# A change to a kernel

A Trainium2 kernel in raw Bass. Each change is traced through the code before it is run; then its result is given, and at the end why.

## The inputs

From the reference program:

~~~python
kernel_name = 'mk_gps_d2_gnn_r32_91c959'
~~~

The reference program's inputs, by name, type and shape:

~~~text
x: float32 [625, 256]
src: int32 [20625]
dst: int32 [20625]
edge_type_8: int32 [20625]
edge_weight1: float32 [20625, 1]
L0_gnn_basis: float32 [4, 256, 256]
L0_gnn_comp: float32 [8, 4]
L0_gnn_loop_weight: float32 [256, 256]
L0_gnn_bias_param: float32 [256]
L0_mix_Wq: float32 [256, 256]
L0_mix_bq: float32 [256]
L0_mix_Wk: float32 [256, 256]
L0_mix_bk: float32 [256]
L0_mix_Wv: float32 [256, 256]
L0_mix_bv: float32 [256]
L0_mix_Wo: float32 [256, 256]
L0_mix_bo: float32 [256]
L0_mix_W1: float32 [256, 1024]
L0_mix_b1: float32 [1024]
L0_mix_W2: float32 [1024, 256]
L0_mix_b2: float32 [256]
L0_mix_ln1_g: float32 [256]
L0_mix_ln1_b: float32 [256]
L0_mix_ln2_g: float32 [256]
L0_mix_ln2_b: float32 [256]
L0_ffn_Wr: float32 [256, 8]
L0_ffn_br: float32 [8]
L0_ffn_ln_g: float32 [8, 256]
L0_ffn_ln_b: float32 [8, 256]
L0_ffn_W1: float32 [8, 256, 1024]
L0_ffn_b1: float32 [8, 1024]
L0_ffn_W2: float32 [8, 1024, 256]
L0_ffn_b2: float32 [8, 256]
L1_gnn_W_bases: float32 [256, 128]
L1_gnn_W_comb: float32 [256, 96]
L1_gnn_b_comb: float32 [96]
L1_gnn_conv_bias: float32 [256]
L1_gnn_gn_weight: float32 [256]
L1_gnn_gn_bias: float32 [256]
L1_gnn_gn_mean_scale: float32 [256]
L1_mix_W_qk: float32 [2, 256, 256]
L1_mix_b_qk: float32 [2, 256]
L1_mix_W_v: float32 [256, 256]
L1_mix_b_v: float32 [256]
L1_mix_gamma: float32 [256]
L1_mix_beta: float32 [256]
L1_ffn_Wr: float32 [256, 64]
L1_ffn_br: float32 [64]
L1_ffn_W1: float32 [64, 256, 512]
L1_ffn_b1: float32 [64, 512]
L1_ffn_W2: float32 [64, 512, 256]
L1_ffn_b2: float32 [64, 256]
~~~

## The kernel

This version passes the check below. Parts that the changes do not touch are left out, as marked.

~~~python
from contextlib import ExitStack
import concourse.bass as bass
from concourse import mybir
F32 = mybir.dt.float32
BF16 = mybir.dt.bfloat16
I32 = mybir.dt.int32
U32 = mybir.dt.uint32
F16 = mybir.dt.float16
ALU = mybir.AluOpType
ACT = mybir.ActivationFunctionType
AX = mybir.AxisListType
N = 625
TP = 125
NT = N // TP
D = 256
KD = D // 128
NP = N + 1
HN = NP // 2
E = 20625
EP = 125
EC = E // EP
R0 = 8
NB0 = 4
DFF = 1024
E0, H0 = 8, 1024
E1, H1 = 64, 512
DB = 128
NH, NK, FH = 8, 12, 32
CAP = 64
NBLK = E0 + (2 * N - E0) // 128
NFULL = 14
SPARE = E1 * CAP
GC = 3
EG = EC // GC
WIN = 16
NW = -(-N // WIN)
NPAD = NW * WIN
KC = 3 * NB0 + 1
# ... lines 39 to 44 stand in the diff
NMB = -(-E // MB)
NDB = -(-NMB // 2)
# ... lines 47 to 55 left out
class Chain:
    def __init__(self, eng, sem):
        self.eng, self.sem, self.n, self.off = eng, sem, 0, None
    def mark(self, ins):
        self.n += 1
        ins.then_inc(self.sem, 1)
    def wait(self):
        self.eng.wait_ge(self.sem, self.n if self.off is None else self.off + self.n)
    def done(self, ins):
        self.mark(ins)
        self.wait()
    def enter(self, i, k):
        self.off, self.k, self.n0 = i * k, k, self.n
    def leave(self, count):
        assert self.n - self.n0 == self.k, (self.n - self.n0, self.k)
        self.n, self.off = self.n0 + self.k * count, None
def gps_kernel(nc, a):
    with ExitStack() as ctx:
        def sb(name, shape, dt=F32):
            return ctx.enter_context(nc.sbuf_tensor(name, shape, dt))
        def sem(name):
            return ctx.enter_context(nc.semaphore(name))
        ps = ctx.enter_context(nc.psum_tensor("ps", [128, 8, 512], F32))
        iota_f = sb("iota_f", [128, 128])
        iota16 = sb("iota16", [128, NPAD], F16)
        ident = sb("ident", [128, 128])
# ... lines 82 to 85 left out
        srcf = sb("srcf", [EP, EC])
        dstf = sb("dstf", [EP, EC])
        dstw = sb("dstw", [EP, EC])
        winlow = sb("winlow", [1, EG], I32)
        wide = sb("wide", [1, 1], I32)
        srcs = sb("srcs", [128, E // 128], I32)
        unsorted = sb("unsorted", [EP, 1])
# ... lines 93 to 112 left out
        basis = arena[:, 0:NB0 * KD * D].rearrange("p (b c d) -> p b c d", b=NB0, c=KD)
        adj5 = arena[0:TP, 6144:6144 + 5 * NT * NPAD].rearrange("p (k t n) -> p k t n", k=5, t=NT)
# ... lines 115 to 123 left out
        w1 = arena[:, 2048:2048 + KD * DFF].rearrange("p (c h) -> p c h", c=KD)
        w2 = arena[:, 2048 + KD * DFF:2048 + 2 * KD * DFF].rearrange("p (c d) -> p c d", c=DFF // 128)
        wr0 = sb("wr0", [128, KD, E0])
        wr1 = sb("wr1", [128, KD, E1])
        wbc = sb("wbc", [128, KD, DB + NH * NK])
        lwq, lwk, lwv = wq, wkv[:, :, 0:D], wkv[:, :, D:2 * D]
        x = sb("x", [TP, NT, D])
        xn = sb("xn", [TP, NT, D])
# ... lines 132 to 138 stand in the diff
        maskb = stage[:, :].bitcast(BF16)[:, 0:NT * N].rearrange("p (t n) -> p t n", t=NT)
        big = sb("big", [128, 8, NP])
        qphi = sb("qphi", [128, KD, NP])
        kphi_all = sb("kphi", [128, NT, D])
# ... lines 143 to 146 left out
        ksbd = sb("ksbd", [128, KD, 128])
        tmpf = sb("tmpf", [128, NP])
# ... lines 149 to 165 stand in the diff
        dinv = sb("dinv", [TP, NT])
        max5 = sb("max5", [128, 5])
# ... lines 168 to 178 left out
        get = sb("get", [TP, 2, NT], U32)
# ... lines 180 to 182 left out
        flat = big[:, :, :].rearrange("p a b -> p (a b)")
# ... lines 184 to 186 left out
        aflag = held_rows[0:EP, 1500:1583].bitcast(BF16)[:, 0:EC]
        srcpm = held_rows[0:EP, 1584:1584 + EC].bitcast(I32)
        dpm = held_rows[0:EP, 1752:1752 + EC].bitcast(I32)
        dnx = held_rows[0:EP, 1920:1920 + EC].bitcast(I32)
        dcmp = held_rows[0:EP, 2088:2088 + EC]
        src16 = held_rows[0:EP, 2256:2339].bitcast(F16)[:, 0:EC]
        span = held_rows[:, 2340:2344].rearrange("p (h k) -> p h k", h=2)
        glow, ghigh, gover = (held_rows[0:1, 2344 + k * EG:2344 + (k + 1) * EG] for k in range(3))
        raw128 = held_rows[:, 2512:2768].bitcast(I32).rearrange("p (h e) -> p h e", h=2)
        row128 = held_rows[:, 2768:3024].rearrange("p (h e) -> p h e", h=2)
# ... lines 197 to 203 left out
        ohs = flat[0:EP, 1296:1296 + GC * NPAD].bitcast(BF16).rearrange("p (s u n) -> p s u n", s=2, u=GC)
        weighted = flat[0:EP, 3216:3216 + GC * KC * WIN].bitcast(BF16).rearrange("p (s u k n) -> p s u k n", s=2, u=GC,
                                                                                k=KC)
# ... lines 207 to 214 stand in the diff
        arep = late[:, 1024:1792].bitcast(BF16).rearrange("p (s n) -> p s n", s=3)
        runs = late[:, 1792:2816].rearrange("p (s n) -> p s n", s=2)
# ... lines 217 to 235 left out
        zerow = zerob[:, :].bitcast(F32).unsqueeze(1)
# ... lines 237 to 252 left out
        xs = nc.dram_tensor("xs", [SPARE + 2 * N, D], F32, kind="Internal")
        fys = nc.dram_tensor("fys", [NBLK * 128, D], F32, kind="Internal")
# ... lines 255 to 258 left out
        ld_basis = sem("ld_basis")
        ld_w, ld_lw = sem("ld_w"), sem("ld_lw")
        consts_ready = sem("consts_ready")
        dchain, achain, pchain = sem("dve_step"), sem("act_step"), sem("pool_step")
        ld_lists, ld_comp, ld_qkv, ld_wo = sem("ld_lists"), sem("ld_comp"), sem("ld_qkv"), sem("ld_wo")
        types_ready, types_mm, types_out = sem("types_ready"), sem("types_mm"), sem("types_out")
# ... lines 265 to 270 stand in the diff
        wide_out = sem("wide_out")
        acc_zero, flushed, slow_step = sem("acc_zero"), sem("flushed"), sem("slow_step")
        e_oh, e_used, sums_out = sem("e_oh"), sem("e_used"), sem("sums_out")
        p_mm, p_out = sem("p_mm"), sem("p_out")
        lists_ready, lists_stored, ends_got = sem("lists_ready"), sem("lists_stored"), sem("ends_got")
# ... lines 276 to 287 left out
        tr_mm, tr_copied = sem("tr_mm"), sem("tr_copied")
        m_mm, m_out, m_pre, m_exp = sem("m_mm"), sem("m_out"), sem("m_pre"), sem("m_exp")
        m_relu = sem("m_relu")
# ... lines 291 to 305 left out
        xs_zero, put_ready, xs_put = sem("xs_zero"), sem("put_ready"), sem("xs_put")
# ... lines 307 to 320 left out
        def row(name, parts=TP):
            return rows[0:parts, ROWS.index(name), :]
# ... lines 323 to 327 left out
        n_w = 7
# ... lines 329 to 376 left out
        def _(sp):
# ... lines 378 to 417 left out
            sp.wait_ge(lists_ready, 2)
            sp.dma_start(src_list.ap().rearrange("(p c) -> p c", p=EP), src16[:, :]).then_inc(lists_stored, 16)
# ... lines 420 to 423 left out
            sp.dma_start(basis[:, :, :, :], a["L0_gnn_basis"].rearrange("b (c p) d -> p b c d", p=128)
                         ).then_inc(ld_basis, 16)
            sp.dma_start(wo[:, :, :], chunked(a["L0_mix_Wo"])).then_inc(ld_wo, 16)
# ... lines 427 to 433 stand in the diff
                             (wr1[:, :, :], chunked(a["L1_ffn_Wr"])),
                             (wbc[:, :, 0:DB], chunked(a["L1_gnn_W_bases"])),
                             (wbc[:, :, DB:], chunked(a["L1_gnn_W_comb"])),
                             (b2e1[:, :], a["L1_ffn_b2"])):
                sp.dma_start(dst, src).then_inc(ld_w, 16)
            sp.wait_ge(m_mm, 7)
# ... lines 440 to 522 left out
        def _(pool):
# ... lines 524 to 529 left out
            pool.tensor_copy(identb[:, :], ident[:, :]).then_inc(consts_ready, 1)
# ... lines 531 to 539 left out
            step.done(pool.memset(sameunit[:, :], 1.0))
            step.done(pool.affine_select(out=sameunit[:, :], in_=sameunit[:, :], compare_op=ALU.is_ge, fill=0.0,
# ... lines 542 to 548 stand in the diff
                    for t in range(NT):
                        pool.indirect_dma_start(xs.ap(), bass.IndirectOffsetOnAxis(ap=put[:, k, t:t + 1], axis=0),
                                                xn[:, t, :], None).then_inc(xs_put, 16)
# ... lines 552 to 557 left out
            pool.wait_ge(xs_zero, 16 * 5)
            dispatch(0)
            for q in range(2):
                pool.wait_ge(fy_stored[q], 16 * ((NFULL + 1 - q) // 2))
            def rest():
                for q in range(2):
                    pool.wait_ge(fy_stored[q], 16 * ((NBLK + 1 - q) // 2))
# ... lines 565 to 598 left out
        def _(pe):
# ... lines 600 to 610 left out
            def turned():
                pe.wait_ge(tr_copied, ntr[0])
# ... lines 613 to 631 left out
            pe.matmul(ps[0:EP, 3, 0:EG], ones[0:1, 0:EP], glow, start=True, stop=True).then_inc(ed_mm, 1)
            pe.wait_ge(comp_ready, 1)
            pe.wait_ge(types_out, 3)
            for q in range((NCU + 1) // 2):
                if q >= 3:
                    pe.wait_ge(coef_out, q - 2)
                for u in range(2 * q, min(2 * q + 2, NCU)):
# ... lines 639 to 649 stand in the diff
                nm[0] += 1
                m.then_inc(m_mm, 1)
            def feature_half(out, w, src, j, hf):
                for k in range(KD):
                    m = pe.matmul(out, w[:, k, j * 128:(j + 1) * 128], src[:, k, hf * HN:(hf + 1) * HN],
                                  start=(k == 0), stop=(k == KD - 1))
                return m
            def feature_major(w, src, j, b0):
# ... lines 658 to 665 stand in the diff
                    for k in range(KD):
                        m = pe.matmul(ps[0:TP, 6 + t // 2 % 2, (t % 2) * D:(t % 2 + 1) * D],
                                      xnT[:, k, t * TP:(t + 1) * TP], loopw[:, k, :], start=(k == 0),
                                      stop=(k == KD - 1))
                m.then_inc(adj_mm, 1)
            def turn_vectors():
                pe.wait_ge(ld_vec, 16 * n_vec)
                pe.wait_ge(sums_out, 2)
# ... lines 674 to 679 left out
            def queries(j):
                if j:
                    pe.wait_ge(m_out, 1)
                else:
                    turned()
                product(feature_major(wq, xnT, j, 6))
            def keys_values(t):
                pe.wait_ge(m_out, max(2, t + 1))
                for k in range(KD):
                    m = pe.matmul(ps[0:TP, 6 + t % 2, :], xnT[:, k, t * TP:(t + 1) * TP], wkv[:, k, :],
                                  start=(k == 0), stop=(k == KD - 1))
                product(m)
            def key_value_sums():
                pe.wait_ge(m_out, 7)
# ... lines 694 to 698 left out
            def attend(i):
                j, hf = i // 2, i % 2
                pe.wait_ge(m_out, 8 + i)
                pe.matmul(ps[:, 6, 0:HN], ksbd[:, j, :], qphi[:, j, hf * HN:(hf + 1) * HN], start=True, stop=True)
                product(pe.matmul(ps[:, 7, 0:HN], kvbd[:, j, :], qphi[:, j, hf * HN:(hf + 1) * HN],
                                  start=True, stop=True))
            def attended(t):
                pe.wait_ge(ld_wo, 16)
                pe.wait_ge(m_out, 12 if t < 2 else 12 + t - 1)
                for k in range(KD):
                    m = pe.matmul(ps[0:TP, 6 + t % 2, 0:D], xT2[:, k, t * TP:(t + 1) * TP], wo[:, k, :],
                                  start=(k == 0), stop=(k == KD - 1))
                product(m)
# ... lines 712 to 730 stand in the diff
            def window_sums(s, u, first):
                for t in range(NT):
                    at = s * 1536 + t * TCOL
                    m = pe.matmul(psflat[:, at:at + KC * WIN], ohs[:, s, u, t * TP:t * TP + 128],
                                  weighted[:, s, u].rearrange("p k n -> p (k n)"),
                                  start=first and t % 2 == 0, stop=False, skip_group_check=True)
                return m
            def narrow_groups():
# ... lines 739 to 750 stand in the diff
                    if w:
                        pe.wait_ge(flushed, w)
                    clear(range(3), 128)
                    with pe.Fori(0, EG) as i:
                        pe.wait_ge(e_oh, i + (w * EG + 1))
# ... lines 756 to 764 stand in the diff
                wide_groups()
                pe.nop()
            with pe.Else():
# ... lines 768 to 821 stand in the diff
                    for k in range(KD):
# ... lines 823 to 1158 left out
        def _(act):
            def sqrt_of(dst, src, count):
                act.wait_ge(var_ready, count)
                nc.scalar.activation(dst, src, ACT.Sqrt).then_inc(rstd_ready, 1)
            act.sem_inc(moe_act, 2)
# ... lines 1164 to 1170 left out
            for q in range((NCU + 1) // 2):
                act.wait_ge(coef_mm, q + 1)
# ... lines 1173 to 1209 stand in the diff
            def gates():
                moe["r"] += 1
# ... lines 1212 to 1227 left out
            def load_block(s, c):
                n_ = no(s, c, 0)
                act.dma_start(fx[:, c % 2, :], xs.ap()[bass.ds(n_ * 128, 128), :]).then_inc(fx_loaded[c % 2], 16)
# ... lines 1231 to 1324 left out
        def _(dve):
            v = nc.vector
            step = Chain(dve, dchain)
            done, mark = step.done, step.mark
            def mark_free(ins):
                ins.then_inc(mx_agg, 1)
# ... lines 1331 to 1336 stand in the diff
            ntr = [0]
            def turn(dst, b0=0):
# ... lines 1339 to 1351 left out
            def layernorm(dst, src, last=True):
                for t in range(NT):
                    mark(v.bn_stats(stats[:, t, :], src[:, t, :]))
                step.wait()
# ... lines 1356 to 1370 left out
            def all_tiles(name):
                return row(name).unsqueeze(1).to_broadcast([TP, NT, D])
            def affine(dst, g, b):
                done(tt(dst[:, :, :], dst[:, :, :], all_tiles(g), ALU.mult))
                return tt(dst[:, :, :], dst[:, :, :], all_tiles(b), ALU.add)
# ... lines 1376 to 1401 left out
            tt(compblk[:, :, :], compk[:, :].unsqueeze(1).to_broadcast([CU * R0, CU, KC]),
               sameunit[:, :].unsqueeze(2).to_broadcast([CU * R0, CU, KC]), ALU.mult).then_inc(comp_ready, 1)
            dve.wait_ge(ed_mm, 1)
            tt(types[:, :, :], ps[0:EP, 1, 0:EC].unsqueeze(2).to_broadcast([EP, EC, R0]),
               iota_f[0:EP, 0:R0].unsqueeze(1).to_broadcast([EP, EC, R0]), ALU.is_equal).then_inc(types_ready, 1)
# ... lines 1407 to 1410 left out
            done(v.tensor_reduce(ghigh, ps[0:1, 2, 256:256 + EC].rearrange("p (g u) -> p g u", u=GC), AX.X,
                                 ALU.max))
            dve.wait_ge(ed_low, 1)
# ... lines 1414 to 1440 stand in the diff
            def add_last(bank):
                return tt(x[:, 4, :], x[:, 4, :], ps[0:TP, bank, 0:D], ALU.add)
            def add_loop(part):
                dve.wait_ge(adj_mm, part + 1)
                (add_last(6) if part else add_four(6)).then_inc(sums_out, 1)
            def keep_vectors():
# ... lines 1447 to 1451 left out
                step.wait()
                dve.wait_ge(tr_copied, ntr[0])
                dve.wait_ge(sums_out, 2)
                done(tt(x[:, :, :], x[:, :, :], row("gbias").unsqueeze(1).to_broadcast([TP, NT, D]), ALU.add))
                mark(v.memset(vext[:, :, :, 128:129], 1.0))
            def queries(j):
                dve.wait_ge(m_mm, j + 1)
# ... lines 1459 to 1491 left out
            def attend(i):
                j, hf = i // 2, i % 2
                dve.wait_ge(m_mm, 9 + i)
                t3 = tmpf[:, hf * HN:(hf + 1) * HN]
                done(v.tensor_scalar(t3, ps[:, 6, 0:HN], 1e-6, None, ALU.add))
                done(v.reciprocal(t3, t3))
                tt(xT2[:, j, hf * HN:(hf + 1) * HN], ps[:, 7, 0:HN], t3, ALU.mult).then_inc(m_out, 1)
                dve.wait_ge(m_out, 9 + i)
            def attended(t):
                dve.wait_ge(m_mm, 13 + t)
                done(tt(ya[:, t, :], ps[0:TP, 6 + t % 2, 0:D], row("bo"), ALU.add))
                tt(ya[:, t, :], ya[:, t, :], xn[:, t, :], ALU.add).then_inc(m_out, 1)
            def first_norm():
                dve.wait_ge(m_out, 17)
                layernorm(ya, ya, last=False)
                affine(ya, "ln1_g", "ln1_b").then_inc(norm_ready, 1)
                nnorm[0] += 1
                dve.wait_ge(norm_ready, nnorm[0])
            def mixed_turn(j):
                ntr[0] += 1
# ... lines 1512 to 1526 stand in the diff
            def weigh_window(chain, s, cols):
                chain.done(tt(ohw[:, s], iota_f[0:EP, 0:WIN].unsqueeze(1).to_broadcast([EP, GC, WIN]),
                              cols.unsqueeze(2).to_broadcast([EP, GC, WIN]), ALU.is_equal))
            def spread_window(s, at):
                return tt(weighted[:, s], ohw[:, s].unsqueeze(2).to_broadcast([EP, GC, KC, WIN]),
                          coef[:, at, :].unsqueeze(3).to_broadcast([EP, GC, KC, WIN]), ALU.mult)
            def one_hot(s, u, col):
# ... lines 1534 to 1567 stand in the diff
                sums = psflat[0:TP, 0:NT * TCOL].rearrange("p (t n) -> p t n", t=NT)
                for w in range(NW):
                    wide_step.done(v.tensor_scalar(dstw[:, :], dstf[:, :], float(w * WIN), None, ALU.subtract))
                    with dve.Fori(0, EG) as i:
                        wide_step.enter(i, 1)
                        dve.wait_ge(e_used, i + (w * EG + 1))
                        at = bass.ds(i * GC, GC)
# ... lines 1575 to 1577 left out
                        spread_window(0, at).then_inc(e_oh, 1)
                        wide_step.leave(EG)
                    dve.wait_ge(e_used, (w + 1) * EG + 1)
                    win = slice(w * WIN, (w + 1) * WIN)
                    v.tensor_copy(adj5[:, 0:5, :, win], rows_of(sums, 0, 5)).then_inc(slow_flush, 1)
# ... lines 1583 to 1585 left out
                    dve.wait_ge(slow_flush, 3 * w + 2)
                    tt(adj5[:, 0:4, :, win], adj5[:, 0:4, :, win], rows_of(sums, 9, 13), ALU.add
# ... lines 1588 to 1620 stand in the diff
                dve.wait_ge(r_mm, r0 + 1)
                step.done(tt(lg[:, :, 0:ne], ps[0:TP, 6, 0:NT * ne].rearrange("p (t e) -> p t e", t=NT),
                             rb[0:TP, :].unsqueeze(1).to_broadcast([TP, NT, ne]), ALU.add))
                for k in range(2):
# ... lines 1625 to 1627 left out
                    step.wait()
                    for t in range(NT):
                        mark(v.max_index(i8[:, t, :], m8[:, t, :], cur[:, t, 0:ne]))
                    step.wait()
# ... lines 1632 to 1765 left out
            def one_hot(i):
                d = PE_DB[i]
                n = min(2 * MB, E - d * 2 * MB)
                dve.wait_ge(srep_loaded[i % 2], 16 * (i // 2 + 1))
                if i >= 2:
                    dve.wait_ge(msg_mm, min(2 * PE_DB[i - 2] + 2, NMB))
                for t in range(NT):
                    m = v.tensor_scalar(onehot[:, i % 2, t, 0:n], srep[:, i % 2, 0:n], nodeid[:, t:t + 1], None,
                                        ALU.is_equal)
                m.then_inc(onehot_ready, 1)
# ... lines 1776 to 1825 left out
            def queries():
                for j in range(KD):
                    dve.wait_ge(l_mm, j + 1)
                    c = VCOL["bqk"] + j
                    v.tensor_scalar(qphi[:, j, :].rearrange("p (b n) -> p b n", b=2), ps[:, 2 * j:2 * j + 2, 0:HN],
                                    vecs[:, c:c + 1], None, ALU.add).then_inc(l_out, 1)
# ... lines 1832 to 2052 left out
~~~

## The check

Each version is built for the chip and then run in the instruction-level simulator with its race detector on. The run must end, and the outputs must be finite and agree with the reference within bounds. A version can fail by a data race, a semaphore race, a deadlock, NaN or inf, wrong values, a read of memory that it has not written, or a refusal by the build. The simulator fills memory that was never written with NaN and refuses most reads of bytes that still belong to an earlier tile.

## Change 1, to the kernel above

~~~diff
--- before.py
+++ after.py
@@ -39,6 +39,8 @@
 CU = 15
 NCU = EC // CU
 TCOL = 256
+PARTS = ((0, 2), (2, 4), (4, 5))
+READY = (26, 48)
 ROWCH = (128, EC - 128)
 BIG = 2.0 ** 120
 MB = 512
@@ -132,7 +134,8 @@
         xnT = sb("xnT", [128, KD, NP])
         xT2 = sb("xT2", [128, KD, NP])
         ya = sb("ya", [TP, NT, D])
-        yb = sb("yb", [TP, NT, D])
+        yb_all = sb("yb", [128, NT, D])
+        yb = yb_all[0:TP]
         stats = sb("stats", [TP, NT, 6])
         mv = sb("mv", [TP, NT, 2])
         rstd = sb("rstd", [TP, NT])
@@ -149,17 +152,18 @@
         scr = sb("scr", [128, NP])
         tmpg = scr
         tmpr = scr[0:TP, 0:2 * D]
-        lg = sb("lg", [TP, NT, E1])
-        lg2 = sb("lg2", [TP, NT, E1])
-        m8 = sb("m8", [TP, NT, 8])
-        i8 = sb("i8", [TP, NT, 8], U32)
-        i8f = sb("i8f", [TP, NT, 8])
+        picks = sb("picks", [TP, 3 * NT * E1 + 3 * NT * 8])
+        lg, lg2, comb = (picks[:, k * NT * E1:(k + 1) * NT * E1].rearrange("p (t e) -> p t e", t=NT)
+                         for k in range(3))
+        m8, i8, i8f = (picks[:, 3 * NT * E1 + k * NT * 8:3 * NT * E1 + (k + 1) * NT * 8].rearrange(
+            "p (t e) -> p t e", t=NT) for k in range(3))
+        i8 = i8.bitcast(U32)
         gate = sb("gate", [TP, NT, 4])
-        comb = sb("comb", [TP, NT, E1])
-        combT = sb("combT", [128, N])
+        weights = sb("weights", [128, NT * NH * NK + N + 1])
+        combT = weights[:, NT * NH * NK:NT * NH * NK + N]
         bas = yb
         basT = combT
-        wgt = sb("wgt", [TP, NT, NH * NK])
+        wgt = weights[0:TP, 0:NT * NH * NK].rearrange("p (t k) -> p t k", t=NT)
         agg = big[0:TP, :, :].rearrange("p a b -> p (a b)")[:, 0:NT * 3 * DB].rearrange("p (t n) -> p t n", t=NT)
         aggmT = xT2[:, 0, 0:N]
         deg = sb("deg", [TP, NT])
@@ -207,8 +211,11 @@
         ohw = flat[0:EP, 3840:3840 + GC * WIN].bitcast(BF16).rearrange("p (s u n) -> p s u n", s=2, u=GC)
         coef = flat[0:EP, 3888:3888 + 1073].bitcast(BF16)[:, 0:EC * KC].rearrange("p (c k) -> p c k", k=KC)
         psflat = ps[:, :, :].rearrange("p b n -> p (b n)")
-        gT = [qphi[:, :, :], kphi_all[:, :, :].rearrange("p t d -> p (t d)")[:, 0:KD * NP].rearrange(
-            "p (c n) -> p c n", c=KD)]
+        sums_kept = [region[0:EP, 0:NT * KC * WIN].rearrange("p (t n) -> p t n", t=NT) for region in (picks, weights)]
+        gT = [region[:, 0:KD * 2 * TP].rearrange("p (c n) -> p c n", c=KD) for region in (tmpf, scr)]
+        hid = [region[:, j * NP:(j + 1) * NP] for region in (
+            qphi[:, :, :].rearrange("p c n -> p (c n)"), kphi_all[:, :, :].rearrange("p t d -> p (t d)"),
+            yb_all[:, :, :].rearrange("p t d -> p (t d)"), flat) for j in range(KD)]
         onehot = stage[:, :].bitcast(BF16).rearrange("p (s t n) -> p s t n", s=2, t=NT)
         late = shared[:, 8192:8192 + 4096]
         srep = late[0:TP, 0:1024].bitcast(F16).rearrange("p (s n) -> p s n", s=2)
@@ -265,6 +272,7 @@
         coef_mm, coef_out, comp_ready, unit_mask = (sem("coef_mm"), sem("coef_out"), sem("comp_ready"),
                                                     sem("unit_mask"))
         row_ready, row_mm = sem("row_ready"), sem("row_mm")
+        sums_out2, p_added = sem("sums_out2"), sem("p_added")
         flush_step, slow_flush = sem("flush_step"), sem("slow_flush")
         g_mm, g_out, g_used = sem("g_mm"), sem("g_out"), sem("g_used")
         edges_ready, ed_mm, ed_low, ed_out = sem("edges_ready"), sem("ed_mm"), sem("ed_low"), sem("ed_out")
@@ -427,7 +435,7 @@
             sp.wait_ge(lists_stored, 48)
             sp.wait_ge(row_mm, 1)
             sp.wait_ge(coef_out, 6)
-            sp.wait_ge(wide_out, 1)
+            sp.wait_ge(wide_out, 2)
             for dst, src in ((w1[:, :, :], chunked(a["L0_mix_W1"])),
                              (w2[:, :, :], chunked(a["L0_mix_W2"])),
                              (wr0[:, :, :], chunked(a["L0_ffn_Wr"])),
@@ -542,7 +550,32 @@
                                          base=0, pattern=[[-R0, CU]], channel_multiplier=1))
             pool.affine_select(out=sameunit[:, :], in_=sameunit[:, :], compare_op=ALU.is_ge, fill=0.0, base=R0 - 1,
                                pattern=[[R0, CU]], channel_multiplier=-1).then_inc(unit_mask, 1)
-            pool.memset(adj5[:, :, :, :], 0.0).then_inc(acc_zero, 1)
+            pool.memset(adj5[:, 3:5, :, :], 0.0).then_inc(acc_zero, 1)
+            def rows_of(g, k0, k1):
+                return sums_kept[g % 2][:, :, k0 * WIN:k1 * WIN].rearrange("p t (k n) -> p k t n", n=WIN)
+            def add_sums(g):
+                low = pool.value_load(winlow[0:1, g:g + 1], min_val=0, max_val=N - 1)
+                win = bass.ds(low, WIN)
+                pool.wait_ge(sums_out2, g + 1)
+                if g:
+                    pool.wait_ge(flushed, g)
+                pool.tensor_tensor(adj5[:, 0:5, :, win], adj5[:, 0:5, :, win], rows_of(g, 0, 5), ALU.add
+                                   ).then_inc(flush_step, 1)
+                pool.wait_ge(flush_step, 2 * g + 1)
+                pool.tensor_tensor(adj5[:, 0:4, :, win], adj5[:, 0:4, :, win], rows_of(g, 5, 9), ALU.add
+                                   ).then_inc(flush_step, 1)
+                pool.wait_ge(flush_step, 2 * g + 2)
+                pool.tensor_tensor(adj5[:, 0:4, :, win], adj5[:, 0:4, :, win], rows_of(g, 9, 13), ALU.add
+                                   ).then_inc(flushed, 1)
+            pool.wait_ge(ed_out, 2)
+            pool.wait_ge(acc_zero, 2)
+            spread = pool.value_load(wide[0:1, 0:1], min_val=0, max_val=E)
+            with pool.If(spread < 1):
+                for g in range(EG):
+                    add_sums(g)
+                pool.nop()
+            with pool.Else():
+                pool.nop()
             def dispatch(n):
                 pool.wait_ge(put_ready, n + 1)
                 for k in range(2):
@@ -639,11 +672,6 @@
                     m = pe.matmul(ps[0:EP, 5 + q % 3, (u % 2) * CU * KC:(u % 2 + 1) * CU * KC], typesT[:, u, :],
                                   compblk[:, :, :].rearrange("p c k -> p (c k)"), start=True, stop=True)
                 m.then_inc(coef_mm, 1)
-            pe.wait_ge(row_ready, 1)
-            pe.wait_ge(coef_out, 6)
-            for h, n in ((0, 128), (1, 32)):
-                m = pe.transpose(ps[:, 5, h * 128:h * 128 + n], row128[0:n, h, :], ident[0:n, 0:n])
-            m.then_inc(row_mm, 1)
             pe.wait_ge(ed_out, 2)
             nm = [0]
             def product(m):
@@ -658,8 +686,15 @@
                 for hf in range(2):
                     m = feature_half(ps[:, b0 + hf, 0:HN], w, src, j, hf)
                 return m
+            def list_rows():
+                pe.wait_ge(row_ready, 1)
+                pe.wait_ge(coef_out, 6)
+                for h, n in ((0, 128), (1, 32)):
+                    m = pe.transpose(ps[:, 6, h * 128:h * 128 + n], row128[0:n, h, :], ident[0:n, 0:n])
+                m.then_inc(row_mm, 1)
             def loop_product(part):
                 pe.wait_ge(ld_qkv, 64)
+                pe.wait_ge(wide_out, 2)
                 if part:
                     pe.wait_ge(sums_out, 1)
                 for t in (range(4), (4,))[part]:
@@ -712,19 +747,72 @@
             def mixed_turn(j):
                 pe.wait_ge(m_out, 17)
                 pe.wait_ge(norm_ready, 2)
+                pe.wait_ge(p_added, 1)
                 turned()
                 for t in range(NT):
                     m = pe.transpose(ps[:, 6 + t // 4, t % 4 * TP:(t % 4 + 1) * TP], ya[:, t, j * 128:(j + 1) * 128],
                                      ident[0:TP, 0:TP])
                 m.then_inc(tr_mm, 1)
                 ntr[0] += 1
-            between = {1: [lambda: loop_product(0)], 2: [lambda: loop_product(1)], 4: [turn_vectors], 6: [lambda: queries(0)], 8: [lambda: queries(1)],
-                       11: [lambda: keys_values(0)], 13: [lambda: keys_values(1)], 15: [lambda: keys_values(2)],
-                       17: [lambda: keys_values(3)], 19: [lambda: keys_values(4)], 22: [key_value_sums],
-                       25: [lambda: attend(0)], 27: [lambda: attend(1)], 29: [lambda: attend(2)],
-                       31: [lambda: attend(3)], 34: [lambda: attended(0)], 35: [lambda: attended(1)],
-                       36: [lambda: attended(2)], 37: [lambda: attended(3)], 38: [lambda: attended(4)],
-                       48: [lambda: mixed_turn(0)], 50: [lambda: mixed_turn(1)]}
+            def hidden_half(i):
+                if i == 0:
+                    turned()
+                    pe.wait_ge(ld_w, 16 * n_w)
+                if i >= 2:
+                    pe.wait_ge(m_relu, i - 1)
+                product(feature_half(ps[:, 6 + i % 2, 0:HN], w1, xT2, i // 2, i % 2))
+            def mixed(t):
+                pe.wait_ge(m_relu, 16)
+                if t >= 2:
+                    pe.wait_ge(m_out, 17 + t - 1)
+                for k in range(8):
+                    m = pe.matmul(ps[0:TP, 6 + t % 2, 0:D], hid[k][:, t * TP:(t + 1) * TP], w2[:, k, :],
+                                  start=(k == 0), stop=(k == 7))
+                product(m)
+            def aggregate(part, b, c):
+                i = part * 8 + b * KD + c
+                t0, t1 = PARTS[part]
+                if i % 8 == 0:
+                    pe.wait_ge(flushed, READY[part] if part < 2 else EG)
+                    pe.wait_ge(ld_basis, 16)
+                    pe.wait_ge(m_out, 17 if part == 0 else 22)
+                if i:
+                    pe.wait_ge(g_out, i)
+                for s in range(NT):
+                    m = pe.matmul(ps[:, 6, 0:(t1 - t0) * TP], xn[:, s, c * 128:(c + 1) * 128],
+                                  adj5[:, b, s, t0 * TP:t1 * TP], start=(s == 0), stop=(s == NT - 1))
+                m.then_inc(g_mm, 1)
+            def project(part, b):
+                t0, t1 = PARTS[part]
+                pe.wait_ge(g_out, part * 8 + KD * (b + 1))
+                if b == 0 and part:
+                    pe.wait_ge(p_added, part)
+                for t in range(t0, t1):
+                    for c in range(KD):
+                        m = pe.matmul(ps[0:TP, 7, (t - t0) * D:(t - t0 + 1) * D],
+                                      gT[b % 2][:, c, (t - t0) * TP:(t - t0 + 1) * TP], basis[:, b, c, :],
+                                      start=(b == 0 and c == 0 and t == t0), stop=False, skip_group_check=True)
+                m.then_inc(g_used, 1)
+            def part_steps(part):
+                steps = []
+                for b in range(NB0):
+                    for c in range(KD):
+                        steps.append(lambda b=b, c=c: aggregate(part, b, c))
+                        if b and c == 0:
+                            steps.append(lambda b=b: project(part, b - 1))
+                steps.append(lambda: project(part, NB0 - 1))
+                return steps
+            order = [(0, list_rows), (1, lambda: loop_product(0)), (2, lambda: loop_product(1)), (3, turn_vectors),
+                     (4, lambda: queries(0)), (6, lambda: queries(1))]
+            order += [(7 + t, lambda t=t: keys_values(t)) for t in range(NT)]
+            order += [(13, key_value_sums)]
+            order += [(15 + i, lambda i=i: attend(i)) for i in range(4)]
+            order += [(19 + t, lambda t=t: attended(t)) for t in range(NT)]
+            order += [(READY[0] + 1 + i // 2, f) for i, f in enumerate(part_steps(0))]
+            order += [(35, lambda: mixed_turn(0)), (36, lambda: mixed_turn(1))]
+            order += [(37 + i // 3, lambda i=i: hidden_half(i)) for i in range(16)]
+            order += [(43 + t, lambda t=t: mixed(t)) for t in range(NT)]
+            order += [(READY[1] + 1 + i // 2, f) for i, f in enumerate(part_steps(1))]
             def clear(banks, parts):
                 for b in banks:
                     pe.matmul(ps[0:parts, b, :], zerob[:, 0:parts], zerob[:, :], start=True, stop=True)
@@ -739,12 +827,13 @@
                 for g in range(EG):
                     pe.wait_ge(e_oh, g + 1)
                     if g >= 2:
-                        pe.wait_ge(flushed, g - 1)
+                        pe.wait_ge(sums_out2, g - 1)
                     for u in range(GC):
                         m = window_sums(g % 2, u, u == 0)
                     m.then_inc(e_used, 1)
-                    for piece in between.get(g, ()):
-                        piece()
+                    for at, piece in order:
+                        if at == g:
+                            piece()
             def wide_groups():
                 pe.sem_inc(e_used, 1)
                 for w in range(NW):
@@ -756,9 +845,9 @@
                         for u in range(GC):
                             m = window_sums(0, u, False)
                         m.then_inc(e_used, 1)
-                for g in sorted(between):
-                    for piece in between[g]:
-                        piece()
+                pe.sem_inc(flushed, EG - NW)
+                for at, piece in order:
+                    piece()
             spread = pe.value_load(wide[0:1, 0:1], min_val=0, max_val=E)
             counts = ntr[0], nm[0]
             with pe.If(spread > 0):
@@ -768,54 +857,8 @@
                 ntr[0], nm[0] = counts
                 narrow_groups()
                 pe.nop()
-            def hidden_half(i):
-                if i >= 3:
-                    pe.wait_ge(m_relu, i - 2)
-                product(feature_half(ps[:, 5 + i % 3, 0:HN], w1, xT2, i // 2, i % 2))
-            def mixed(t):
-                pe.wait_ge(m_relu, 16)
-                if t >= 3:
-                    pe.wait_ge(m_out, 17 + t - 2)
-                for k in range(8):
-                    m = pe.matmul(ps[0:TP, 5 + t % 3, 0:D], big[:, k, t * TP:(t + 1) * TP], w2[:, k, :],
-                                  start=(k == 0), stop=(k == 7))
-                product(m)
-            def aggregate(i):
-                b, c, hf = i // 4, i // 2 % 2, i % 2
-                if i >= 2:
-                    pe.wait_ge(g_out, i - 1)
-                for s in range(NT):
-                    m = pe.matmul(ps[:, 3 + i % 2, 0:HN], xn[:, s, c * 128:(c + 1) * 128],
-                                  adj5[:, b, s, hf * HN:(hf + 1) * HN], start=(s == 0), stop=(s == NT - 1))
-                m.then_inc(g_mm, 1)
-            def project(b):
-                pe.wait_ge(g_out, 4 * b + 4)
-                for t in range(NT):
-                    for c in range(KD):
-                        m = pe.matmul(ps[0:TP, t // 2, (t % 2) * D:(t % 2 + 1) * D], gT[b % 2][:, c, t * TP:(t + 1) * TP],
-                                      basis[:, b, c, :], start=(b == 0 and c == 0 and t % 2 == 0), stop=False,
-                                      skip_group_check=True)
-                m.then_inc(g_used, 1)
-            turned()
-            pe.wait_ge(ld_w, 16 * n_w)
-            pe.wait_ge(sums_out, 3)
-            pe.wait_ge(ld_basis, 16)
-            for i in range(16):
-                hidden_half(i)
-                if i % 4 == 3:
-                    aggregate(i // 4)
-            for i in range(4, 8):
-                aggregate(i)
-            for t in range(NT):
-                mixed(t)
-            project(0)
-            for i in range(8, 12):
-                aggregate(i)
-            project(1)
-            for i in range(12, 16):
-                aggregate(i)
-            project(2)
-            project(3)
+            for step in part_steps(2):
+                step()
             moe = dict(h=0, y=0, r=0)
             def router(ne, w_r, b2, logits_src):
                 for t in range(NT):
@@ -1173,37 +1216,63 @@
                 n = min(2, NCU - 2 * q) * CU
                 nc.scalar.copy(coef[:, 2 * q * CU:2 * q * CU + n, :].rearrange("p c k -> p (c k)"),
                                ps[0:EP, 5 + q % 3, 0:n * KC]).then_inc(coef_out, 1)
-            for j in range(KD):
+            def query_exp(j):
                 act.wait_ge(m_pre, j + 1)
                 nc.scalar.activation((tmpf, tmpg)[j][:, :], (tmpf, tmpg)[j][:, :], ACT.Exp).then_inc(m_exp, 1)
-            for q in range(4):
-                act.dma_start(xs.ap()[0:SPARE, :].rearrange("(q p r) d -> q p r d", q=4, p=128)[q],
-                              zerow.to_broadcast([128, SPARE // 512, D])).then_inc(xs_zero, 16)
-            act.dma_start(fys.ap()[NFULL * 128:NBLK * 128, :].rearrange("(p r) d -> p r d", p=128),
-                          zerow.to_broadcast([128, NBLK - NFULL, D])).then_inc(xs_zero, 16)
-            for t in range(NT):
+            def zero_rows():
+                for q in range(4):
+                    act.dma_start(xs.ap()[0:SPARE, :].rearrange("(q p r) d -> q p r d", q=4, p=128)[q],
+                                  zerow.to_broadcast([128, SPARE // 512, D])).then_inc(xs_zero, 16)
+                act.dma_start(fys.ap()[NFULL * 128:NBLK * 128, :].rearrange("(p r) d -> p r d", p=128),
+                              zerow.to_broadcast([128, NBLK - NFULL, D])).then_inc(xs_zero, 16)
+            def key_exp0(t):
                 act.wait_ge(m_pre, 3 + t)
                 nc.scalar.activation(tmpr[:, (t % 2) * D:(t % 2 + 1) * D], tmpr[:, (t % 2) * D:(t % 2 + 1) * D],
                                      ACT.Exp).then_inc(m_exp, 1)
-            sqrt_of(rstd[:, :], rstd[:, :], 2)
-            def keep_aggregate(i):
-                b, c, hf = i // 4, i // 2 % 2, i % 2
-                act.wait_ge(g_mm, i + 1)
-                if b >= 2 and i % 4 == 0:
-                    act.wait_ge(g_used, b - 1)
-                nc.scalar.copy(gT[b % 2][:, c, hf * HN:(hf + 1) * HN], ps[:, 3 + i % 2, 0:HN]).then_inc(g_out, 1)
-            for i in range(16):
+            def keep_hidden_half(i):
                 act.wait_ge(m_mm, 18 + i)
                 c = VCOL["b1"] + i // 2
-                nc.scalar.activation(big[:, i // 2, i % 2 * HN:(i % 2 + 1) * HN], ps[:, 5 + i % 3, 0:HN], ACT.Relu,
+                nc.scalar.activation(hid[i // 2][:, i % 2 * HN:(i % 2 + 1) * HN], ps[:, 6 + i % 2, 0:HN], ACT.Relu,
                                      bias=vecs[:, c:c + 1]).then_inc(m_relu, 1)
-                if i % 4 == 3:
-                    keep_aggregate(i // 4)
-            for i in range(4, 12):
-                keep_aggregate(i)
-            sqrt_of(rstd[:, :], rstd[:, :], 3)
-            for i in range(12, 16):
-                keep_aggregate(i)
+            def keep_aggregate(part, b, c):
+                act.wait_ge(g_mm, part * 8 + b * KD + c + 1)
+                if c == 0 and part * NB0 + b >= 2:
+                    act.wait_ge(g_used, part * NB0 + b - 1)
+                n = (PARTS[part][1] - PARTS[part][0]) * TP
+                nc.scalar.copy(gT[b % 2][:, c, 0:n], ps[:, 6, 0:n]).then_inc(g_out, 1)
+            def kept_part(part):
+                return [lambda b=b, c=c: keep_aggregate(part, b, c) for b in range(NB0) for c in range(KD)]
+            def keep_sums(g):
+                act.wait_ge(e_used, g + 1)
+                if g >= 2:
+                    act.wait_ge(flushed, g - 1)
+                at = g % 2 * 1536
+                nc.scalar.copy(sums_kept[g % 2],
+                               psflat[0:TP, at:at + NT * TCOL].rearrange("p (t n) -> p t n", t=NT)[:, :, 0:KC * WIN]
+                               ).then_inc(sums_out2, 1)
+            order = [(4, lambda: query_exp(0)), (6, lambda: query_exp(1))]
+            order += [(7 + t, lambda t=t: key_exp0(t)) for t in range(NT)]
+            order += [(13, zero_rows), (25, lambda: sqrt_of(rstd[:, :], rstd[:, :], 2))]
+            agg_at = [i for i in range(12) if i not in (3, 6, 9, 11)]
+            order += [(READY[0] + 1 + agg_at[i] // 2, f) for i, f in enumerate(kept_part(0))]
+            order += [(37 + i // 3, lambda i=i: keep_hidden_half(i)) for i in range(16)]
+            order += [(48, lambda: sqrt_of(rstd[:, :], rstd[:, :], 3))]
+            order += [(READY[1] + 1 + agg_at[i] // 2, f) for i, f in enumerate(kept_part(1))]
+            act.wait_ge(ed_out, 2)
+            spread = act.value_load(wide[0:1, 0:1], min_val=0, max_val=E)
+            with act.If(spread < 1):
+                for g in range(EG):
+                    keep_sums(g)
+                    for at, piece in order:
+                        if at == g:
+                            piece()
+                act.nop()
+            with act.Else():
+                for at, piece in order:
+                    piece()
+                act.nop()
+            for step in kept_part(2):
+                step()
             for n in (4, 5):
                 sqrt_of(rstd[:, :], rstd[:, :], n)
             moe = dict(r=0)
@@ -1331,6 +1400,7 @@
             def tt(out, p, q, op):
                 return v.tensor_tensor(out, p, q, op)
             v.memset(zerob[:, :], 0.0).then_inc(consts_ready, 1)
+            v.memset(adj5[:, 0:3, :, :], 0.0).then_inc(acc_zero, 1)
             for dst in (xnT, xT2, qphi):
                 mark(v.memset(dst[:, :, N:NP], 0.0))
             step.wait()
@@ -1414,27 +1484,33 @@
             done(tt(ghigh, ghigh, glow, ALU.subtract))
             mark(v.tensor_copy(winlow[:, :], glow))
             done(v.tensor_scalar(gover, ghigh, float(WIN), None, ALU.is_ge))
+            for part in range(2):
+                done(v.tensor_scalar(ghigh[:, READY[part]:EG], glow[:, READY[part]:EG], float(PARTS[part][1] * TP), None,
+                                     ALU.is_lt))
+                done(tt(gover[:, READY[part]:EG], gover[:, READY[part]:EG], ghigh[:, READY[part]:EG], ALU.max))
             v.tensor_reduce(wide[:, :], gover, AX.X, ALU.max).then_inc(ed_out, 1)
             dve.wait_ge(ed_mm, 2)
             tt(dstw[:, :].rearrange("p (g u) -> p g u", u=GC),
                dstf[:, :].rearrange("p (g u) -> p g u", u=GC),
                ps[0:EP, 3, 0:EG].unsqueeze(2).to_broadcast([EP, EG, GC]), ALU.subtract).then_inc(ed_out, 1)
             dve.wait_ge(ed_out, 2)
-            dve.wait_ge(ld_lists, 96)
-            mark(v.tensor_copy(src16[:, :], srcpm))
-            mark(v.tensor_copy(row128[:, 0, :], raw128[:, 0, :]))
-            v.tensor_copy(row128[0:32, 1, :], raw128[0:32, 1, :]).then_inc(row_ready, 1)
-            done(v.memset(dcmp[:, :], 0.0))
-            mark(tt(dcmp[0:EP, 0:EC - 1], dpm[:, 0:EC - 1], dnx[:, 0:EC - 1], ALU.not_equal))
-            done(tt(dcmp[0:EP - 1, EC - 1:EC], dpm[0:EP - 1, EC - 1:EC], dnx[0:EP - 1, EC - 1:EC], ALU.not_equal))
-            v.tensor_scalar(aflag[:, :], dcmp[:, :], -BIG, None, ALU.mult).then_inc(lists_ready, 2)
-            dve.wait_ge(lists_ready, 2)
-            done(v.memset(dcmp[:, :], 0.0))
-            mark(tt(dcmp[0:EP, 0:EC - 1], dpm[:, 0:EC - 1], dnx[:, 0:EC - 1], ALU.is_gt))
-            done(tt(dcmp[0:EP - 1, EC - 1:EC], dpm[0:EP - 1, EC - 1:EC], dnx[0:EP - 1, EC - 1:EC], ALU.is_gt))
-            v.tensor_reduce(unsorted[:, :], dcmp[:, :], AX.X, ALU.add).then_inc(wide_out, 1)
-            dve.wait_ge(row_mm, 1)
-            mark(v.tensor_copy(srcs[:, 0:160], ps[:, 5, 0:160]))
+            def edge_lists():
+                dve.wait_ge(ld_lists, 96)
+                mark(v.tensor_copy(src16[:, :], srcpm))
+                mark(v.tensor_copy(row128[:, 0, :], raw128[:, 0, :]))
+                v.tensor_copy(row128[0:32, 1, :], raw128[0:32, 1, :]).then_inc(row_ready, 1)
+                done(v.memset(dcmp[:, :], 0.0))
+                mark(tt(dcmp[0:EP, 0:EC - 1], dpm[:, 0:EC - 1], dnx[:, 0:EC - 1], ALU.not_equal))
+                done(tt(dcmp[0:EP - 1, EC - 1:EC], dpm[0:EP - 1, EC - 1:EC], dnx[0:EP - 1, EC - 1:EC], ALU.not_equal))
+                v.tensor_scalar(aflag[:, :], dcmp[:, :], -BIG, None, ALU.mult).then_inc(lists_ready, 2)
+                dve.wait_ge(lists_ready, 2)
+                done(v.memset(dcmp[:, :], 0.0))
+                mark(tt(dcmp[0:EP, 0:EC - 1], dpm[:, 0:EC - 1], dnx[:, 0:EC - 1], ALU.is_gt))
+                done(tt(dcmp[0:EP - 1, EC - 1:EC], dpm[0:EP - 1, EC - 1:EC], dnx[0:EP - 1, EC - 1:EC], ALU.is_gt))
+                v.tensor_reduce(unsorted[:, :], dcmp[:, :], AX.X, ALU.add).then_inc(wide_out, 1)
+            def keep_rows_list():
+                dve.wait_ge(row_mm, 1)
+                v.tensor_copy(srcs[:, 0:160], ps[:, 6, 0:160]).then_inc(wide_out, 1)
             def add_four(b0):
                 return tt(x[:, 0:4, :], x[:, 0:4, :], ps[0:TP, b0:b0 + 2, :].rearrange("p b (t d) -> p (b t) d", t=2),
                           ALU.add)
@@ -1512,15 +1588,34 @@
                 dve.wait_ge(tr_mm, ntr[0])
                 mark(v.tensor_copy(xT2[:, j, 0:4 * TP], ps[:, 6, 0:4 * TP]))
                 v.tensor_copy(xT2[:, j, 4 * TP:N], ps[:, 7, 0:TP]).then_inc(tr_copied, 1)
-            between = {2: [lambda: add_loop(0)], 3: [lambda: add_loop(1)], 5: [keep_vectors], 7: [lambda: queries(0)], 9: [lambda: queries(1)],
-                       12: [lambda: keys_values(0)], 14: [lambda: keys_values(1)], 16: [lambda: keys_values(2)],
-                       18: [lambda: keys_values(3)], 20: [lambda: keys_values(4)], 23: [key_value_sums],
-                       26: [lambda: attend(0)], 28: [lambda: attend(1)], 30: [lambda: attend(2)],
-                       32: [lambda: attend(3)], 35: [lambda: attended(0)], 36: [lambda: attended(1)],
-                       37: [lambda: attended(2)], 38: [lambda: attended(3)], 39: [lambda: attended(4)],
-                       43: [first_norm], 49: [lambda: mixed_turn(0)], 51: [lambda: mixed_turn(1)]}
-            dve.wait_ge(acc_zero, 1)
-            flushes = Chain(dve, flush_step)
+            def mixed(t):
+                dve.wait_ge(m_mm, 34 + t)
+                tt(ya[:, t, :], ya[:, t, :], ps[0:TP, 6 + t % 2, 0:D], ALU.add).then_inc(m_out, 1)
+            def add_bias():
+                done(tt(ya[:, :, :], ya[:, :, :], all_tiles("b2"), ALU.add))
+            def second_norm():
+                dve.wait_ge(m_out, 22)
+                layernorm(ya, ya, last=False)
+                done(affine(ya, "ln2_g", "ln2_b"))
+                done(tt(x[:, :, :], x[:, :, :], ya[:, :, :], ALU.add))
+            def add_part(part):
+                t0, t1 = PARTS[part]
+                dve.wait_ge(g_used, NB0 * (part + 1))
+                m = tt(x[:, t0:t1, :], x[:, t0:t1, :],
+                       ps[0:TP, 7, 0:(t1 - t0) * D].rearrange("p (t d) -> p t d", t=t1 - t0), ALU.add)
+                m.then_inc(p_added, 1)
+                dve.wait_ge(p_added, part + 1)
+            order = [(0, edge_lists), (1, keep_rows_list), (2, lambda: add_loop(0)), (3, lambda: add_loop(1)),
+                     (4, keep_vectors), (5, lambda: queries(0)), (6, lambda: queries(1))]
+            order += [(7 + t, lambda t=t: keys_values(t)) for t in range(NT)]
+            order += [(14, key_value_sums)]
+            order += [(15 + i, lambda i=i: attend(i)) for i in range(4)]
+            order += [(19 + t, lambda t=t: attended(t)) for t in range(NT)]
+            order += [(24, first_norm), (34, lambda: add_part(0)), (35, lambda: mixed_turn(0)),
+                      (36, lambda: mixed_turn(1)), (37, add_bias)]
+            order += [(43 + t, lambda t=t: mixed(t)) for t in range(NT)]
+            order += [(48, second_norm), (EG - 1, lambda: add_part(1))]
+            dve.wait_ge(acc_zero, 2)
             wide_step = Chain(dve, slow_step)
             def rows_of(sums, k0, k1):
                 return sums[:, :, k0 * WIN:k1 * WIN].rearrange("p t (k n) -> p k t n", n=WIN)
@@ -1534,34 +1629,19 @@
                 return v.tensor_scalar(ohs[:, s, u, :], iota16[0:EP, :], col, None, ALU.is_equal)
             def narrow_groups():
                 for g in range(EG + 2):
-                    f, s = g - 2, g % 2
-                    sums = psflat[0:TP, s * 1536:s * 1536 + NT * TCOL].rearrange("p (t n) -> p t n", t=NT)
-                    if f >= 0:
-                        low = dve.value_load(winlow[0:1, f:f + 1], min_val=0, max_val=N - 1)
-                        win = bass.ds(low, WIN)
-                        dve.wait_ge(e_used, f + 1)
-                        if f:
-                            dve.wait_ge(flushed, f)
-                        flushes.mark(tt(adj5[:, 0:5, :, win], adj5[:, 0:5, :, win], rows_of(sums, 0, 5), ALU.add))
+                    if g >= 2:
+                        dve.wait_ge(e_used, g - 1)
                     if g < EG:
+                        s = g % 2
+                        weigh_window(wide_step, s, dstw[:, g * GC:(g + 1) * GC])
+                        for u in range(GC):
+                            one_hot(s, u, srcf[:, g * GC + u:g * GC + u + 1])
                         dve.wait_ge(coef_out, min(g * GC // (2 * CU) + 1, 6))
-                        weigh_window(flushes, s, dstw[:, g * GC:(g + 1) * GC])
-                        one_hot(s, 0, srcf[:, g * GC:g * GC + 1])
-                    if f >= 0:
-                        flushes.wait()
-                        flushes.mark(tt(adj5[:, 0:4, :, win], adj5[:, 0:4, :, win], rows_of(sums, 5, 9), ALU.add))
-                    if g < EG:
-                        one_hot(s, 1, srcf[:, g * GC + 1:g * GC + 2])
-                        one_hot(s, 2, srcf[:, g * GC + 2:g * GC + 3])
-                    if f >= 0:
-                        flushes.wait()
-                        tt(adj5[:, 0:4, :, win], adj5[:, 0:4, :, win], rows_of(sums, 9, 13), ALU.add
-                           ).then_inc(flushed, 1)
-                    if g < EG:
                         spread_window(s, slice(g * GC, (g + 1) * GC)).then_inc(e_oh, 1)
-                    if f >= 0:
-                        for piece in between.get(f, ()):
-                            piece()
+                    if g >= 2:
+                        for at, piece in order:
+                            if at == g - 2:
+                                piece()
                 dve.wait_ge(flushed, EG)
             def wide_groups():
                 dve.wait_ge(coef_out, 6)
@@ -1588,33 +1668,23 @@
                        ).then_inc(slow_flush, 1)
                     dve.wait_ge(slow_flush, 3 * w + 3)
                     v.memset(held[:, :], 0.0).then_inc(flushed, 1)
-                for g in sorted(between):
-                    for piece in between[g]:
-                        piece()
+                for at, piece in order:
+                    piece()
             spread = dve.value_load(wide[0:1, 0:1], min_val=0, max_val=E)
             counts = step.n, nsq[0], nnorm[0], ntr[0]
-            with dve.If(spread > 0):
-                wide_groups()
+            with dve.If(spread < 1):
+                narrow_groups()
                 dve.nop()
             with dve.Else():
                 step.n, nsq[0], nnorm[0], ntr[0] = counts
-                narrow_groups()
+                wide_step.n = 0
+                wide_groups()
                 dve.nop()
             v.memset(held[:, :], 0.0).then_inc(sums_out, 1)
             for s in range(NT):
                 tt(adjT[:, s, s * TP:(s + 1) * TP], adjT[:, s, s * TP:(s + 1) * TP], ident[0:TP, 0:TP],
                    ALU.add).then_inc(adj_ready, 1)
-            for t in range(NT):
-                dve.wait_ge(m_mm, 34 + t)
-                done(tt(yb[:, t, :], ps[0:TP, 5 + t % 3, 0:D], row("b2"), ALU.add))
-                tt(yb[:, t, :], yb[:, t, :], ya[:, t, :], ALU.add).then_inc(m_out, 1)
-            dve.wait_ge(m_out, 22)
-            layernorm(yb, yb, last=False)
-            done(affine(yb, "ln2_g", "ln2_b"))
-            done(tt(x[:, :, :], x[:, :, :], yb[:, :, :], ALU.add))
-            dve.wait_ge(g_used, 4)
-            mark(add_four(0))
-            done(add_last(2))
+            add_part(2)
             moe = dict(y=0, r=0, x=0, g=0)
             def router(ne, rb, kept):
                 r0 = moe["r"]
~~~

### Trace

1. Hunks in order.
   - Constants PARTS and READY are added.
   - `yb` becomes a view of `yb_all`. `picks` packs lg, lg2, comb, m8, i8 and i8f; `weights` packs wgt and combT.
   - `sums_kept`, `gT` (tmpf/scr) and `hid` are new aliases. Semaphores sums_out2 and p_added are new.
   - SP waits `wide_out` 2. Pool zeroes adj5[3:5] and runs `add_sums`; DVE zeroes adj5[0:3].
   - PE moves list_rows to bank 6 and interleaves hidden, mixed, aggregate and project through `order`.
   - ACT gains `keep_sums` and its own order inside an If. DVE computes the READY test, moves edge_lists into pieces, and loses the flush.

2. Sizes. `sums_kept` takes NT*KC*WIN = 5*13*16 = 1040 columns. `picks` has 3*320+3*40 = 1080 and `weights` has 480+626 = 1106. `gT` takes 2*250 = 500 of 626. `hid` takes two runs of 626 = 1252 per region: qphi has 1252, kphi_all and yb_all have 1280, and flat ends at 1252 before `ohs` at 1296. All fit. Space growth is one column.

3. Does the sums pipeline order its slots? PE group g uses banks 0-2 (s=0) or columns 1536..2815, banks 3-5 (s=1), and waits `sums_out2` >= g-1. ACT increments that after copying group g-2, the previous owner. ACT waits `flushed` >= g-1 before rewriting sums_kept[g%2], which is Pool's finish of g-2. For g=2: PE needs sums_out2 1, ACT needs flushed 1. For g=54: 53 and 53. Pool reads SBUF only, and its three adds are separated by `flush_step` 2g+1, 2g+2 and then `flushed` g. Each wait names exactly the preceding add, so the read-modify-writes on overlapping windows stay ordered.

4. First PSUM use. Group 1 starts bank 5, where coef blocks q=0 and q=3 lay. Piece 0, `list_rows`, waits `coef_out` 6 before PE reaches group 1. Its own bank 6 held q=1 and q=4, which the same wait covers. `loop_product` waits `wide_out` 2, so bank 6 is not overwritten before the srcs copy. Banks 1-3 were read by DVE before `ed_out` 2.

5. Early deadlock check. A DVE piece f runs in trip f+2, after giving e_oh f+3 (while f+2 is below EG), and of e_used that trip needs only f+1. PE gives e_used f+1 before its own pieces at f. Trip 2: e_used 1 is there, edge_lists gives row_ready, and PE leaves list_rows. Trip 3: e_used 2, then keep_rows_list meets row_mm, and loop_product(0) goes on. Trip 7: DVE queries(0) waits for ACT's query_exp(0), placed after keep_sums(4), which needs only e_used 5 and flushed 3. No cycle forms.

6. Middle: first_norm sits at DVE 24 (trip 26), its sqrt at ACT 25. ACT needs e_used 26; PE group 25 needs e_oh 26, already given, and sums_out2 24. PE has no piece at 24 or 25. It closes. m_mm counts: 2+5+1+4+5 = 17, so hidden starts at 18 and mixed at 34, as ACT and DVE wait.

7. Aggregate schedule. part_steps puts aggregates at indices 0,1,2,4,5,7,8,10; `agg_at` drops 3,6,9,11 and matches. PE index 1 in group 27 waits g_out 1, given by ACT after keep_sums(27), and e_used 28 is already signalled. Buffer b=2 waits g_used 1; part 1 b=0 waits g_used 3, the project of part 0's b=2. Both are the last reader of that gT. Part 2 waits g_used 7, again the right one.

8. Can a late window touch columns being aggregated? Part 0 reads columns 0..249 after `flushed` 26. The new test marks any group from 26 on with glow < 250 as wide, so remaining Pool windows start at 250 or later. Part 1 likewise uses 48 and 500. ghigh is overwritten only after gover has been computed under `done`. A forced wide run would still give flushed 40+15 = 55. PE adds its 15 only after waiting flushed 39, so parts 0 and 1 find their columns finished and part 2 waits 55.

9. Banks 6 and 7 under aggregate/project. Part 0 waits m_out 17, so both are drained. `project` sets start once per bank; by the Trainium skill's PSUM page that clears has_written over the whole 2 KiB bank for the written quadrants, so the second tile at column 256 overwrites first and then accumulates. mixed_turn waits p_added 1, while project(3) had waited g_out 8; thus ACT and DVE reads of both banks are over. Part 1 waits m_out 22, past the mixed reads. Part 2 waits p_added 2.

10. Aliases. tmpf's last DVE use is attend, and scr's key exponentials end before m_out 8; the first gT write follows g_mm, which follows m_out 17. hid writes start after mixed_turn: qphi and kphi_all readers ended by m_out 12. hid[k] is rewritten only once, and mixed waits m_relu 16. picks and weights are used by the router after DVE's `flushed` EG. The body of layernorm is partly left out, so scratch use there cannot be checked.

11. Hidden and mixed slots: hidden i waits m_relu i-1 (i=2: 1, half 0 drained; i=15: 14). Mixed t waits m_out 16+t, the add of t-2. add_bias changes ya only after tr_mm of both transposes. second_norm at trip 50 needs ACT's piece 48 after e_used 49; PE group 48 has no piece. Part 1 ends at 49+11//2 = 54, the last group, and add_part(1) is at 54.

12. Zeroing: DVE covers k 0..2, Pool 3..4, and both consumers wait acc_zero 2. Earlier tenants of the arena lie in left-out lines. SP's w1/w2 load ends at column 6144, where adj5 begins, and its wide_out 2 wait follows the edge-list work on held_rows.

13. Chain counters: step.n and the others are restored for the second branch, and wide_step.n is reset to 0 before the wide code. Pool operands are SBUF only, which suits an engine without PSUM access. A two-input read through GpSimd is slow, not wrong.

14. Nothing found fails. The riskiest new access is PE reading adj5 columns while Pool still adds to later windows; the READY test with `flushed` READY[part] closes it. Residual risk lies in left-out aliases. The forecast is a pass.

Verdict before the run: it passes the check (chance of passing: 82 in 100).

### Result

The version passed the check. It also gave the right result on a Trainium2 chip.

## Why change 1 passed

A near version failed with a data race:

~~~text
PsumBankConflict: PSUM bank conflict (core 0): PE WRITE(ps) and the earlier DVE READ(ps) both use PSUM bank 7, partitions 0-31, and nothing orders them: the earlier instruction is DVE instruction #334 and engine PE is only synchronized with DVE instructions through #328.
Prior Instruction I-10724 : DVE TensorTensor wait:S[g_used]>=4 out=[dt.float32@x_set:[[1280, 125], [1, 512]]] in=[dt.float32@x_set:[[1280, 125], [1, 512]], dt.float32@ps_set+3584:[[4096, 125], [1, 512]]] op=AluOpType.add  update:S[p_added]++1
[cut]
~~~

From that version to this one:

~~~diff
--- before.py
+++ after.py
@@ -748,4 +748,5 @@
                 pe.wait_ge(m_out, 17)
                 pe.wait_ge(norm_ready, 2)
+                pe.wait_ge(p_added, 1)
                 turned()
                 for t in range(NT):
~~~

The weakest place is bank 7 between `add_part(0)` and `mixed_turn(0)`. `add_part(0)` reads `ps[0:TP, 7, 0:512]`. On PE the next user of that bank is the transpose of tile t = 4 in `mixed_turn`, into `ps[:, 6 + t // 4, ...]`, which is bank 7.

`mixed_turn`'s other waits all count events before that read. `m_out` 17 comes from `attended`, `norm_ready` 2 from `first_norm` (DVE piece 24), and `turned()` counts copies made before it. `add_part(0)` is DVE piece 34. Only `pe.wait_ge(p_added, 1)` counts the read itself.

The near version lacks exactly that line. Its message names the DVE add with `wait:S[g_used]>=4`, input `ps_set+3584` (7*512, bank 7) and update `S[p_added]++1`, which is `add_part(0)`. PE was synchronized with DVE only through #328, the read being #334. The PE instruction's own line is cut, so the t = 4 transpose is likely rather than named.

For `mixed_turn(1)`, `turned()` waits for a copy that DVE makes after the add. Bank 6 is covered separately: `project(0, 3)` waits `g_out` 8, ACT's last copy of part 0.

The deciding rule is the Trainium skill's PSUM page: two engines on one bank and quadrant need an order. The message applies it. The near version on a chip: not run.

The trace in hindsight. The forecast was right. Step 9 decided it: "mixed_turn waits p_added 1" is the line the near version lacks, and the step joins it to the reads of banks 6 and 7. It does not show that `m_out` 17, `norm_ready` 2 and `turned()` would fall short alone. Step 14 ranked the `adj5` reads as riskiest, while the near version broke on bank 7. Step 10 on layernorm scratch and step 12 on earlier arena tenants rested on left-out lines; the pass and the right result on a chip settle those for the branch that ran. Step 8's arithmetic for the wide branch holds in the code, but no printed run shows that branch.

To carry over. When phases are interleaved so that PE reuses a PSUM bank which another engine drains, check that some wait of PE covers that drain, for example on a semaphore incremented by that drain itself or by a later compute instruction of the draining engine. Waits on events earlier in the draining engine's stream do not cover it.
